# A change to a kernel

A Trainium2 kernel in raw Bass. Each change is traced through the code before it is run; then its result is given, and at the end why.

## The inputs

From the reference program:

~~~python
kernel_name = 'mk_lm_tower_d1_tok_ids1024_r4_0fcf2e'
~~~

The reference program's inputs, by name, type and shape:

~~~text
x: int32 [8, 512]
L0_tok_emb: float32 [8000, 256]
L0_attn_Wk: float32 [256, 1024]
L0_attn_Wv: float32 [256, 1024]
L0_attn_Wo: float32 [1024, 256]
L0_attn_gate: float32 [16, 2]
L0_attn_freqs: float32 [16, 64]
L0_ffn_w1: float32 [1024, 256]
L0_ffn_conv_w: float32 [1024, 1, 3]
L0_ffn_conv_b: float32 [1024]
L0_ffn_w2: float32 [256, 1024]
~~~

## The kernel

This version passes the check below. Parts that the changes do not touch are left out, as marked.

~~~python
from contextlib import ExitStack
import numpy as np
import concourse.bass as bass
from concourse import mybir
F32 = mybir.dt.float32
F16 = mybir.dt.float16
I32 = mybir.dt.int32
U32 = mybir.dt.uint32
ALU = mybir.AluOpType
ACT = mybir.ActivationFunctionType
AX = mybir.AxisListType
P = 128
SEQS, T, D, C = 8, 512, 256, 1024
VOCAB = 8000
TT = T // P
CT = C // P
DT = D // P
ROWS = SEQS * TT
GROUPS = 4
GC = CT // GROUPS
ROUND = 1.5 * 2.0**23
UNIT = 64.0
ROUND_UNIT = ROUND * UNIT
TURN = 2.0 * np.pi
PHASE = 10.0
KEY_SCALE = float(np.float32(PHASE * UNIT / TURN))
SIN_SCALE = float(np.nextafter(np.float32(TURN / UNIT), np.float32(0)))
TURN_HI = np.floor(TURN * 2**12) / 2**12
TURN_LO = float(np.float32(TURN - TURN_HI))
INV_TURN = float(np.float32(1 / TURN))
PI_DOWN = float(np.nextafter(np.float32(np.pi), np.float32(0)))
HALF_PI = float(np.float32(np.pi / 2))
Q16 = 1536.0
LN_EPS = 1e-5
QUANT_EPS = 1e-5
KEYS = 3
def key_buffer(j):
    return j % KEYS
def key_before(j):
    return max(i for i in range(j - CT, j) if i % CT % KEYS == j % KEYS)
UP = {3: (0, 1, 2), 4: (3, 4, 5), 5: (6, 7, None)}
def up_tiles(j, ffn):
    return UP.get(j, (None,) * 3) if ffn else (None,) * 3
def upto(b, j, per=CT):
    return b * per + (j + 1)
def wait_for(eng, sem, count):
    if isinstance(count, int) and count <= 0:
        return
    eng.wait_ge(sem, count)
def build(nc, tokens, emb, w_key, w_value, w_out, small, w_up, w_down, shape_consts, out):
    with ExitStack() as ctx:
        def sb(name, shape, dt=F32):
            return ctx.enter_context(nc.sbuf_tensor(name, shape, dt))
        def ps(name, shape, dt=F32):
            return ctx.enter_context(nc.psum_tensor(name, shape, dt))
        def sem(name):
            return ctx.enter_context(nc.semaphore(name))
# ... lines 58 to 66 left out
        taps = sb("taps", [P, CT * 3])
# ... lines 68 to 70 left out
        up_w = sb("up_w", [P, DT, C], F16)
# ... lines 72 to 89 left out
        norm2 = sb("norm2", [P, TT, 2])
        rstd2 = sb("rstd2", [P, 2, TT])
        offset2 = sb("offset2", [P, 2, TT])
        aggregate_go = sb("aggregate_go", [P, 1])
        h2 = sb("h2", [P, TT, D])
        x_norm = sb("x_norm", [P, TT, D])
        x_parts = sb("x_parts", [P, 2, DT, T], F16)
        xq_parts = sb("xq_parts", [P, 2, DT, T], F16)
# ... lines 98 to 101 left out
        rot = [sb(f"rot{i}", [P, 4, T]) for i in range(2)]
        att = [sb(f"att{i}", [P, T]) for i in range(2)]
        hid = sb("hid", [P, CT, T])
        hid_q = [sb(f"hid_q{i}", [P, C], F16) for i in range(2)]
        hid_qt = [sb(f"hid_qt{i}", [P, CT, P], F16) for i in range(2)]
        sqrt_diags = sb("sqrt_diags", [P, TT, P])
        amax = sb("amax", [P, TT])
        x_unscale = sb("x_unscale", [P, TT])
        x_scale = sb("x_scale", [P, TT])
        hmax = sb("hmax", [P, TT])
        h_unscale = sb("h_unscale", [P, TT])
# ... lines 113 to 116 left out
        w_scale = sb("w_scale", [P, 2])
        key_stage = prod[0][:, :, :].rearrange("p a t -> p (a t)")
        value_stage = prod[1][:, :, :].rearrange("p a t -> p (a t)")
        mem_flat = [m[:, :, :].rearrange("p a t -> p (a t)") for m in mem]
        up_stage = mem_flat[0][:, 0:DT * C]
        down_stage = mem_flat[1][:, 0:CT * D]
        pos_row = h2[:, 0:2, :].rearrange("p a d -> p (a d)")
        ones = att[0][:, 0:P]
        angles = [rotor[:, g * GC:(g + 1) * GC, 0, :] for g in range(GROUPS)]
        turns = [hid[:, g * GC:(g + 1) * GC, :] for g in range(GROUPS)]
        uv_ps = ps("uv_ps", [P, 2 * T])
        u_ps, v_ps = uv_ps[:, 0:T], uv_ps[:, T:2 * T]
        o_ps = ps("o_ps", [P, TT, D])
        turn_ps = ps("turn_ps", [P, 2 * T])
        hp = [ps(f"hp{i}", [P, T]) for i in range(2)]
        turned_hid = [turn_ps[:, :], uv_ps[:, :]]
        qt_ps = [hp[0][:, :].bitcast(F16), o_ps[:, 0:2, :].rearrange("p a d -> p (a d)").bitcast(F16)]
        down_ps = [hp[1][:, 0:D], o_ps[:, 2, :]]
        def buffer(p, i, buffers):
            return buffers[i % 2 if isinstance(p, int) and p == SEQS - 1 else 0]
        idx_in, key_in, value_in, out_w_in = sem("idx_in"), sem("key_in"), sem("value_in"), sem("out_w_in")
        up_in, down_in, small_in = sem("up_in"), sem("down_in"), sem("small_in")
        encoded = [sem("encoded_first"), sem("encoded_second"), sem("encoded_others")]
        gathered = [sem("gathered_first"), sem("gathered_second"), sem("gathered_others")]
        consts_set, idents_cleared, idents_set = sem("consts_set"), sem("idents_cleared"), sem("idents_set")
        pos_set, pos_ready, angle_ready, turns_rounded, turns_ready = (
            sem("pos_set"), sem("pos_ready"), sem("angle_ready"), sem("turns_rounded"), sem("turns_ready"))
        angle_step, rotor_abs, rotor_ready = sem("angle_step"), sem("rotor_abs"), sem("rotor_ready")
        key_hi, value_hi, weights_split = sem("key_hi"), sem("value_hi"), sem("weights_split")
        abs_summed, abs_total, w_step, ternary, colsum_ready, colsum_set = (
            sem("abs_summed"), sem("abs_total"), sem("w_step"), sem("ternary"), sem("colsum_ready"), sem("colsum_set"))
        zeros_set = sem("zeros_set")
        stats1_ready, norm1_ready, rstd1_step = sem("stats1_ready"), sem("norm1_ready"), sem("rstd1_step")
        x_ready, xt_ready, x_hi, x_rest, x_lo = (
            sem("x_ready"), sem("xt_ready"), sem("x_hi"), sem("x_rest"), sem("x_lo"))
        u_ready, v_ready, round_ready, frac_ready = sem("u_ready"), sem("v_ready"), sem("round_ready"), sem("frac_ready")
        whole_ready = sem("whole_ready")
        abs_ready, trig_ready, prod_ready = sem("abs_ready"), sem("trig_ready"), sem("prod_ready")
        scanned, filled, post_ready, pair_ready, att_ready, out_done = (
            sem("scanned"), sem("filled"), sem("post_ready"), sem("pair_ready"), sem("att_ready"), sem("out_done"))
        roots_set = sem("roots_set")
        h2_ready, stats2_ready, norm2_ready, rstd2_step = (
            sem("h2_ready"), sem("stats2_ready"), sem("norm2_ready"), sem("rstd2_step"))
        x2_ready, quant_step, xq_ready, xqt_ready, xq_hi, xq_rest, xq_lo = (
            sem("x2_ready"), sem("quant_step"), sem("xq_ready"), sem("xqt_ready"), sem("xq_hi"), sem("xq_rest"),
            sem("xq_lo"))
        up_ready, mid_ready, left_ready, conv_ready, hid_ready = (
            sem("up_ready"), sem("mid_ready"), sem("left_ready"), sem("conv_ready"), sem("hid_ready"))
        ht_ready, hscale_step, outscale_ready, hq_ready, qt_ready, qt_copied, down_ready, y_ready = (
            sem("ht_ready"), sem("hscale_step"), sem("outscale_ready"), sem("hq_ready"), sem("qt_ready"),
            sem("qt_copied"), sem("down_ready"), sem("y_ready"))
        out_bank, last_pair, last_turned = sem("out_bank"), sem("last_pair"), sem("last_turned")
        stored = sem("stored")
        def h_tile(b, i, n=1):
            return h[:, bass.ds((b * TT + i) * D, n * D)]
        block = ctx.enter_context(nc.Block())
        @block.sync
        def _(sp):
# ... lines 175 to 189 left out
            def store(b):
                wait_for(sp, y_ready, upto(b, TT - 1, TT))
                sp.dma_start(out[:, bass.ds(b * TT * D, TT * D)], h_tile(b, 0, TT)).then_inc(stored, 16)
            with sp.Fori(0, SEQS) as b:
                store(b)
            sp.wait_ge(stored, 16 * SEQS)
        @block.gpsimd
        def _(pool):
# ... lines 198 to 200 left out
            pool.memset(minus_ident16[:, :], 0.0).then_inc(idents_cleared, 1)
            pool.iota(hid[:, CT - 1, :].bitcast(I32), pattern=[[1, T]], base=0, channel_multiplier=0).then_inc(pos_set, 1)
            def gather(b):
                part = min(b, 2)
                if b <= 2:
                    pool.wait_ge(encoded[part], 16)
                for i in range(b * TT, (b + 1) * TT):
                    pool.indirect_dma_start(
                        out=h[:, i * D:(i + 1) * D], out_offset=None, in_=emb,
                        in_offset=bass.IndirectOffsetOnAxis(ap=idx[:, i:i + 1].bitcast(U32), axis=0),
                        bounds_check=VOCAB - 1, oob_is_err=True, compute_op=ALU.add).then_inc(gathered[part], 16)
            def rsqrt(norm, rstd, step, base):
                shifted, result = rstd[:, 0, :], rstd[:, 1, :]
                pool.tensor_tensor(shifted, norm[:, :, 1], c_eps[:, :], ALU.add).then_inc(step, 1)
                wait_for(pool, step, base + 1)
                pool.tensor_tensor(result, shifted, c_minus_half[:, :], ALU.pow).then_inc(step, 1)
            def scales(norm, rstd, offset, step, base):
                rsqrt(norm, rstd, step, base)
                minus_mean, result = offset[:, 0, :], offset[:, 1, :]
                pool.tensor_tensor(minus_mean, norm[:, :, 0], c_minus_one[:, :], ALU.mult).then_inc(step, 1)
                wait_for(pool, step, base + 3)
                pool.tensor_tensor(result, minus_mean, rstd[:, 1, :], ALU.mult).then_inc(step, 1)
            def norm1_scales(b):
                wait_for(pool, norm1_ready, b + 1)
                wait_for(pool, x_ready, b)
                scales(norm1, rstd1, offset1, rstd1_step, b * 4)
            def norm2_scales(p):
                wait_for(pool, norm2_ready, p + 1)
                scales(norm2, rstd2, offset2, rstd2_step, p * 4)
# ... lines 230 to 239 left out
            def fill(b, j):
                wait_for(pool, scanned, upto(b, j))
                m, q = mem[j % 2], prod[j % 2]
                pool.tensor_tensor(m[:, :, 1:T + 1:2], m[:, :, 0:T:2], q[:, :, 0:T:2], ALU.add).then_inc(filled, 1)
            def add_parts(b, j):
                wait_for(pool, post_ready, upto(b, j))
                r = rot[j % 2]
                pool.tensor_tensor(r[:, 0:2, :], r[:, 0:2, :], r[:, 2:4, :], ALU.add).then_inc(pair_ready, 1)
                wait_for(pool, pair_ready, upto(b, j))
                wait_for(pool, out_done, upto(b, j - 2))
                pool.tensor_tensor(att[j % 2][:, :], r[:, 0, :], r[:, 1, :], ALU.add).then_inc(att_ready, 1)
            def sequence(b, ffn, more):
                for j in range(CT):
                    if ffn and j == 0:
                        add_parts(b - 1, CT - 1)
                    fill(b, j)
                    if ffn and j == 1:
                        norm2_scales(b - 1)
                    if more and j == 1:
                        norm1_scales(b + 1)
                    if j > 0:
                        add_parts(b, j - 1)
# ... lines 262 to 267 left out
        def _(act):
            act.preload_act_table_set("silu_and_others")
            act.wait_ge(pos_set, 1)
            act.activation(pos_row[:, :], hid[:, CT - 1, :].bitcast(I32), ACT.Copy).then_inc(pos_ready, 1)
            act.wait_ge(small_in, 16)
            act.wait_ge(pos_ready, 1)
            for g in range(GROUPS):
# ... lines 275 to 277 left out
                act.wait_ge(angle_ready, g + 1)
                act.activation(turns[g], angles[g], ACT.Copy, scale=INV_TURN, bias=ROUND).then_inc(turns_rounded, 1)
                act.wait_ge(turns_rounded, g + 1)
                act.activation(turns[g], turns[g], ACT.Copy, bias=-ROUND).then_inc(turns_ready, 1)
            act.wait_ge(key_in, 16)
            act.activation(key_w[:, 0, :, :].rearrange("p k c -> p (k c)"), key_stage, ACT.Copy,
                           scale=KEY_SCALE).then_inc(key_hi, 1)
            def turns_again(g):
                act.wait_ge(angle_step, 2 * (g + 1))
                act.activation(turns[g], angles[g], ACT.Copy, scale=INV_TURN, bias=ROUND).then_inc(turns_rounded, 1)
                act.wait_ge(turns_rounded, GROUPS + g + 1)
                act.activation(turns[g], turns[g], ACT.Copy, bias=-ROUND).then_inc(turns_ready, 1)
            act.wait_ge(zeros_set, 1)
            def rotor_trig(g):
                act.wait_ge(angle_step, 2 * GROUPS + 2 * (g + 1))
                act.activation(turns[g], angles[g], ACT.Abs).then_inc(rotor_abs, 1)
                act.activation(rotor[:, g * GC:(g + 1) * GC, 1, :], angles[g], ACT.Sin).then_inc(rotor_abs, 1)
                act.wait_ge(rotor_abs, 2 * g + 2)
                act.activation(angles[g], turns[g], ACT.Sin, bias=half_pi[:, :], scale=-1.0).then_inc(rotor_ready, 1)
            def normalise(b):
                for i in range(TT):
                    x = act.activation(x_norm[:, i, :], h_tile(b, i), ACT.Identity, scale=rstd1[:, 1, i:i + 1],
                                       bias=offset1[:, 1, i:i + 1])
                x.then_inc(x_ready, 1)
            def split_high(b, k):
                wait_for(act, xt_ready, upto(b, k, DT))
                if k == 0:
                    wait_for(act, v_ready, upto(b, -1))
                act.activation(x_parts[:, 0, k, :], uv_ps[:, k * T:(k + 1) * T], ACT.Copy).then_inc(x_hi, 1)
            def split_low(b, k):
                wait_for(act, x_rest, upto(b, k, DT))
                act.activation(x_parts[:, 1, k, :], uv_ps[:, k * T:(k + 1) * T], ACT.Copy).then_inc(x_lo, 1)
            def residual(p):
                final = isinstance(p, int) and p == SEQS - 1
                wait_for(act, scanned, upto(p, CT - 1) if final else upto(p + 1, 0))
                if not final:
                    wait_for(act, out_done, upto(p, CT - 1))
                for i in range(TT):
                    if final and i % 2 == 0:
                        act.wait_ge(out_bank, i // 2 + 1)
                    r = act.activation(h2[:, i, :], o_ps[:, i, :], ACT.Copy, scale=inv_sqrt[:, i:i + 1])
                r.then_inc(h2_ready, 1)
            def normalise2(p):
                wait_for(act, rstd2_step, (p + 1) * 4)
                for i in range(TT):
                    x = act.activation(x_norm[:, i, :], h2[:, i, :], ACT.Identity, scale=rstd2[:, 1, i:i + 1],
                                       bias=offset2[:, 1, i:i + 1])
                x.then_inc(x2_ready, 1)
            def round_x(p):
                wait_for(act, quant_step, p * 4 + 3)
                for i in range(TT):
                    x = act.activation(x_norm[:, i, :], x_norm[:, i, :], ACT.Copy, scale=x_scale[:, i:i + 1], bias=ROUND)
                x.then_inc(quant_step, 1)
            def split_xq_high(p):
                wait_for(act, xqt_ready, p + 1)
                act.activation(xq_parts[:, 0, :, :].rearrange("p k t -> p (k t)"), turn_ps[:, :], ACT.Copy).then_inc(xq_hi, 1)
            def split_xq_low(p):
                wait_for(act, xq_rest, p + 1)
                act.activation(xq_parts[:, 1, :, :].rearrange("p k t -> p (k t)"), turn_ps[:, :], ACT.Copy).then_inc(xq_lo, 1)
            def round_phase(b, j):
                wait_for(act, u_ready, upto(b, j))
                wait_for(act, frac_ready, upto(b, j - 1))
                act.activation(whole[:, :], u_ps[:, :], ACT.Copy, bias=ROUND_UNIT).then_inc(round_ready, 1)
                wait_for(act, round_ready, upto(b, j))
                act.activation(whole[:, :], whole[:, :], ACT.Copy, bias=-ROUND_UNIT).then_inc(whole_ready, 1)
            def trig(b, j):
                k = key[key_buffer(j)]
                wait_for(act, post_ready, upto(b, key_before(j)))
                wait_for(act, frac_ready, upto(b, j))
                act.activation(k[:, 0, 1:T + 1], u_ps[:, :], ACT.Abs).then_inc(abs_ready, 1)
                act.activation(k[:, 1, 1:T + 1], u_ps[:, :], ACT.Sin, scale=SIN_SCALE)
                wait_for(act, abs_ready, upto(b, j))
                act.activation(k[:, 0, 1:T + 1], k[:, 0, 1:T + 1], ACT.Sin, bias=half_pi[:, :],
                               scale=-SIN_SCALE).then_inc(trig_ready, 1)
            def conv_mid(p, i):
                wait_for(act, up_ready, upto(p, i))
                act.activation(hid[:, i, :], hp[i % 2][:, :], ACT.Copy, scale=taps[:, 3 * i + 1:3 * i + 2]).then_inc(mid_ready, 1)
            def silu(p, i):
                wait_for(act, conv_ready, upto(p, i))
                act.activation(hid[:, i, :], hid[:, i, :], ACT.Silu, bias=bias[:, i:i + 1]).then_inc(hid_ready, 1)
            def quantise(p, i):
                wait_for(act, hscale_step, upto(p, i, TT) * 3)
                if i >= 2:
                    wait_for(act, qt_ready, upto(p, i - 2, TT))
                act.activation(hid_q[i % 2][:, :], buffer(p, i, turned_hid), ACT.Copy, bias=Q16,
                               scale=h_scale[:, i:i + 1]).then_inc(hq_ready, 1)
            def copy_qt(p, i):
                wait_for(act, qt_ready, upto(p, i, TT))
                if i >= 2:
                    wait_for(act, down_ready, upto(p, i - 2, TT))
                act.activation(hid_qt[i % 2][:, :, :].rearrange("p c t -> p (c t)"), buffer(p, i, qt_ps),
                               ACT.Copy).then_inc(qt_copied, 1)
            def sequence(b, ffn, more):
                p = b - 1
                for j in range(CT):
# ... lines 373 to 375 left out
                    if ffn and j == 6:
                        copy_qt(p, 0)
                        quantise(p, 1)
                    if more and j == 3:
                        wait_for(act, rstd1_step, (b + 2) * 4)
                    if j < CT - 1:
# ... lines 382 to 384 left out
                        if ffn and j == 2:
                            round_x(p)
                        if before_third is not None:
                            silu(p, before_third)
# ... lines 389 to 438 left out
            act.wait_ge(value_in, 16)
            act.activation(value_w[:, 0, :, :].rearrange("p k c -> p (k c)"), value_stage, ACT.Copy,
                           scale=UNIT).then_inc(value_hi, 1)
            turns_again(2)
            turns_again(3)
            rotor_trig(0)
            round_phase(0, 0)
            trig(0, 0)
            act.wait_ge(out_w_in, 32)
            act.wait_ge(idents_set, 4)
            for i in range(TT):
                d = act.activation(sqrt_diags[:, i, :], ident[:, :], ACT.Copy, scale=unit_sqrt[:, i:i + 1])
            d.then_inc(roots_set, 1)
            act.wait_ge(colsum_ready, 1)
            act.activation(down_colsum[:, :], hp[1][0:1, 0:D], ACT.Copy).then_inc(colsum_set, 1)
            sequence(0, False, True)
            with act.Fori(1, SEQS - 1) as b:
                sequence(b, True, True)
            sequence(SEQS - 1, True, False)
            last = SEQS - 1
            residual(last)
            normalise2(last)
            round_x(last)
            for k in range(DT):
                act.wait_ge(last_turned, k + 1)
                act.activation(xq_parts[:, 0, k, :], turn_ps[:, k * T:(k + 1) * T], ACT.Copy).then_inc(xq_hi, 1)
            for i in range(CT):
                conv_mid(last, i)
                if i:
                    silu(last, i - 1)
            silu(last, CT - 1)
            quantise(last, 0)
            for i in range(1, TT):
                quantise(last, i)
                copy_qt(last, i - 1)
            copy_qt(last, TT - 1)
        @block.tensor
        def _(pe):
            pe.wait_ge(zeros_set, 1)
            pe.wait_ge(abs_summed, 2)
            pe.matmul(hp[0][:, 0:2], ones, abs_sum[:, :], start=True, stop=True).then_inc(abs_total, 1)
            pe.wait_ge(idents_set, 4)
            def turn_half(dest, k):
                for i in range(TT):
                    tr = pe.matmul(dest[:, k * T + i * P:k * T + (i + 1) * P], x_norm[:, i, k * P:(k + 1) * P],
                                   ident[:, :], is_transpose=True, start=i == 0, stop=False, skip_group_check=True)
                return tr
            def take_off(dest, parts, k):
                return pe.matmul(dest[:, k * T:(k + 1) * T], minus_ident16[:, :], parts[:, 0, k, :], start=False,
                                 stop=True, skip_group_check=True)
            def turn_tokens(b, k):
                if k == 0:
                    wait_for(pe, x_ready, b + 1)
                    wait_for(pe, trig_ready, upto(b, -1))
                else:
                    wait_for(pe, prod_ready, upto(b, -1))
                turn_half(uv_ps, k).then_inc(xt_ready, 1)
            def take_off_high(b, k):
                wait_for(pe, x_hi, upto(b, k, DT))
                take_off(uv_ps, x_parts, k).then_inc(x_rest, 1)
            def project(ps_tile, weights, j, signal, more=False):
                n = 0
                for w, x in ((0, 0), (1, 0), (0, 1)):
                    for k in range(DT):
                        mm = pe.matmul(ps_tile[:, :], weights[:, w, k, j * P:(j + 1) * P], x_parts[:, x, k, :],
                                       start=n == 0, stop=n == 3 * DT - 1 and not more,
                                       skip_group_check=more)
                        n += 1
                mm.then_inc(signal, 1)
            def project_key(b, j):
                if j == 0:
                    wait_for(pe, x_lo, upto(b, -1, DT) + DT)
                wait_for(pe, trig_ready, upto(b, j - 1))
                project(u_ps, key_w, j, u_ready, more=True)
            def project_value(b, j):
                wait_for(pe, prod_ready, upto(b, j - 1))
                project(v_ps, value_w, j, v_ready)
            def drop_turns(b, j):
                wait_for(pe, whole_ready, upto(b, j))
                pe.matmul(u_ps[:, :], minus_ident[:, :], whole[:, :], start=False, stop=True,
                          skip_group_check=True).then_inc(frac_ready, 1)
            def weigh_residual(b):
                wait_for(pe, h2_ready, b)
                for i in range(TT):
                    pe.matmul(o_ps[:, i, :], sqrt_diags[:, i, :], h_tile(b, i), start=i % 2 == 0, stop=False,
                              skip_group_check=True)
            def project_out(b, j):
                wait_for(pe, att_ready, upto(b, j))
                for i in range(TT):
                    mm = pe.matmul(o_ps[:, i, :], att[j % 2][:, i * P:(i + 1) * P], out_w[:, j, :],
                                   start=False, stop=j == CT - 1, skip_group_check=True)
                    if isinstance(b, int) and b == SEQS - 1 and j == CT - 1 and i % 2 == 1:
                        mm.then_inc(out_bank, 1)
                if not (isinstance(b, int) and b == SEQS - 1 and j == CT - 1):
                    mm.then_inc(out_done, 1)
            def turn_xq(p):
                wait_for(pe, xq_ready, p + 1)
                turn_half(turn_ps, 0)
                turn_half(turn_ps, 1).then_inc(xqt_ready, 1)
            def take_off_xq(p):
                wait_for(pe, xq_hi, p + 1)
                take_off(turn_ps, xq_parts, 0)
                take_off(turn_ps, xq_parts, 1).then_inc(xq_rest, 1)
            def up(p, i):
                if i == 0:
                    wait_for(pe, xq_lo, p + (DT if isinstance(p, int) and p == SEQS - 1 else 1))
                if i >= 2:
                    wait_for(pe, conv_ready, upto(p, i - 2))
                for x in range(2):
                    for k in range(DT):
                        mm = pe.matmul(hp[i % 2][:, :], up_w[:, k, i * P:(i + 1) * P], xq_parts[:, x, k, :],
                                       start=x == 0 and k == 0, stop=x == 1 and k == DT - 1)
                mm.then_inc(up_ready, 1)
            def turn_hid(p, i):
                two = isinstance(p, int) and p == SEQS - 1
                if i == 0:
                    wait_for(pe, hid_ready, upto(p, CT - 1))
                elif not two:
                    wait_for(pe, hq_ready, upto(p, i - 1, TT))
                elif i >= 2:
                    wait_for(pe, hq_ready, upto(p, i - 2, TT))
                for c in range(CT):
                    tr = pe.transpose(buffer(p, i, turned_hid)[:, c * P:(c + 1) * P], hid[:, c, i * P:(i + 1) * P],
                                      ident[:, :])
                tr.then_inc(ht_ready, 1)
            def turn_q(p, i):
                two = isinstance(p, int) and p == SEQS - 1
                wait_for(pe, hq_ready, upto(p, i, TT))
                if i >= (2 if two else 1):
                    wait_for(pe, qt_copied, upto(p, i - (2 if two else 1), TT))
                for c in range(CT):
                    tr = pe.transpose(buffer(p, i, qt_ps)[:, c * P:(c + 1) * P], hid_q[i % 2][:, c * P:(c + 1) * P],
                                      ident16[:, :])
                tr.then_inc(qt_ready, 1)
            def down(p, i):
                two = isinstance(p, int) and p == SEQS - 1
                wait_for(pe, qt_copied, upto(p, i, TT))
                if i == 0:
                    wait_for(pe, conv_ready, upto(p, CT - 1))
                elif not two or i >= 2:
                    wait_for(pe, y_ready, upto(p, i - (2 if two else 1), TT))
                for c in range(CT):
                    pe.matmul(buffer(p, i, down_ps), hid_qt[i % 2][:, c, :], down_w[:, c, :], start=c == 0, stop=False)
                pe.matmul(buffer(p, i, down_ps), minus_q16[:, :], down_colsum[:, :], start=False,
                          stop=True).then_inc(down_ready, 1)
            def sequence(b, ffn, more):
                p = b - 1
                for j in range(CT):
                    _, second, third = up_tiles(j, ffn)
                    next_first = up_tiles(j + 1, ffn)[0]
                    if ffn and j == 6:
                        turn_hid(p, 1)
                        turn_q(p, 0)
                    if j < CT - 1:
                        project_key(b, j + 1)
                        if second is not None:
                            up(p, second)
                        project_value(b, j + 1)
                        if ffn and j == 6:
                            down(p, 0)
                        drop_turns(b, j + 1)
                        if j == 2:
                            weigh_residual(b)
                        if ffn and j == 2:
                            turn_xq(p)
                            take_off_xq(p)
                    else:
                        if ffn:
                            turn_hid(p, 3)
                        if more:
                            turn_tokens(b + 1, 0)
                        if ffn:
                            turn_q(p, 2)
                        if more:
                            take_off_high(b + 1, 0)
                            turn_tokens(b + 1, 1)
                            take_off_high(b + 1, 1)
                        if ffn:
                            down(p, 2)
                        if more:
                            project_key(b + 1, 0)
                        if ffn:
                            turn_q(p, 3)
                        if more:
                            project_value(b + 1, 0)
                            drop_turns(b + 1, 0)
                        if ffn:
                            down(p, 3)
                    if third is not None:
                        up(p, third)
                    if ffn and j == 6:
                        turn_hid(p, 2)
                        turn_q(p, 1)
                    if ffn and j == 5:
                        turn_hid(p, 0)
                    if j >= 2:
                        project_out(b, j - 2)
                    elif ffn and j == 0:
                        project_out(p, CT - 2)
                        project_out(p, CT - 1)
                    if next_first is not None:
                        up(p, next_first)
                    if ffn and j == 6:
                        down(p, 1)
# ... lines 643 to 651 left out
            for c in range(CT):
                mm = pe.matmul(hp[1][0:1, 0:D], ones16[:, :], down_w[:, c, :], start=c == 0, stop=c == CT - 1)
            mm.then_inc(colsum_ready, 1)
            pe.wait_ge(out_w_in, 32)
            pe.wait_ge(roots_set, 1)
# ... lines 657 to 677 left out
        def _(dve):
# ... lines 679 to 700 left out
            def subtract_turns(g, n, parts):
                dve.wait_ge(turns_ready, n + 1)
                for k, part in enumerate(parts):
                    if k:
                        dve.wait_ge(angle_step, 2 * n + k)
                    dve.scalar_tensor_tensor(angles[g], turns[g], -part, angles[g], ALU.mult, ALU.add).then_inc(angle_step, 1)
            def subtract_again(g):
                subtract_turns(g, GROUPS + g, (TURN,))
                dve.wait_ge(angle_step, 2 * (GROUPS + g) + 1)
                dve.tensor_scalar(angles[g], angles[g], PI_DOWN, -PI_DOWN, ALU.min, ALU.max).then_inc(angle_step, 1)
            def split_weights(w, stage, scale, high):
                dve.wait_ge(high, 1)
                dve.scalar_tensor_tensor(w[:, 1, :, :].rearrange("p k c -> p (k c)"), stage, scale,
                                         w[:, 0, :, :].rearrange("p k c -> p (k c)"), ALU.mult,
                                         ALU.subtract).then_inc(weights_split, 1)
            subtract_turns(0, 0, (TURN_HI, TURN_LO))
            dve.wait_ge(up_in, 16)
            dve.tensor_reduce(abs_sum[:, 0:1], up_stage, AX.X, ALU.add, apply_absolute_value=True).then_inc(abs_summed, 1)
            subtract_turns(1, 1, (TURN_HI, TURN_LO))
            statistics(0)
# ... lines 721 to 724 left out
            dve.wait_ge(down_in, 16)
            dve.tensor_reduce(abs_sum[:, 1:2], down_stage, AX.X, ALU.add, apply_absolute_value=True).then_inc(abs_summed, 1)
            dve.wait_ge(abs_total, 1)
            dve.tensor_scalar(w_mean[:, :], hp[0][:, 0:2], 1.0 / (C * D), QUANT_EPS, ALU.mult, ALU.max).then_inc(w_step, 1)
            dve.wait_ge(w_step, 1)
            dve.reciprocal(w_scale[:, :], w_mean[:, :]).then_inc(w_step, 1)
            dve.tensor_scalar(taps[:, :], taps_in, w_mean[:, 0:1], None, ALU.mult)
            dve.wait_ge(w_step, 2)
            for n, stage in enumerate((up_stage, down_stage)):
                dve.tensor_scalar(stage, stage, w_scale[:, n:n + 1], 1.0, ALU.mult, ALU.min).then_inc(w_step, 1)
            for n, stage in enumerate((up_stage, down_stage)):
                dve.wait_ge(w_step, 3 + n)
                dve.tensor_scalar(stage, stage, -1.0, ROUND, ALU.max, ALU.add).then_inc(w_step, 1)
            subtract_again(1)
            for n, (stage, w) in enumerate(((up_stage, up_w[:, :, :].rearrange("p k c -> p (k c)")),
                                            (down_stage, down_w[:, :, :].rearrange("p c d -> p (c d)")))):
                dve.wait_ge(w_step, 5 + n)
                dve.tensor_scalar(w, stage, ROUND, None, ALU.subtract).then_inc(ternary, 1)
            split_weights(value_w, value_stage, UNIT, value_hi)
            dve.wait_ge(ternary, 2)
# ... lines 745 to 748 left out
            def products(b, j):
                q, k = prod[j % 2], key[key_buffer(j)]
                if isinstance(b, int) and b == 0 and j % GC == 0:
                    dve.wait_ge(rotor_ready, j // GC + 1)
                v = v_ps[:, :].rearrange("p (a t) -> p a t", a=1).broadcast_to([P, 2, T])
                wait_for(dve, v_ready, upto(b, j))
                wait_for(dve, filled, upto(b, j - 2))
                dve.tensor_tensor(q[:, 0:2, :], v, rotor[:, j, :, :], ALU.mult)
                wait_for(dve, trig_ready, upto(b, j))
                dve.tensor_tensor(q[:, 2:4, :], v, k[:, :, 0:T], ALU.mult).then_inc(prod_ready, 1)
            def scans(b, j):
                q, m = prod[j % 2], mem[j % 2]
                wait_for(dve, prod_ready, upto(b, j))
                wait_for(dve, post_ready, upto(b, j - 2))
                for s in range(4):
                    r = dve.tensor_tensor_scan(m[:, s, 2:T + 2:2], q[:, s, 0:T:2], q[:, s, 1:T:2], 0.0, ALU.add, ALU.add)
                r.then_inc(scanned, 1)
            def rotate_back(b, j):
                m, k = mem[j % 2], key[key_buffer(j)]
                wait_for(dve, filled, upto(b, j))
                wait_for(dve, att_ready, upto(b, j - 2))
                r = rot[j % 2]
                dve.scalar_tensor_tensor(r[:, 0:2, :], m[:, 0:2, 1:T + 1], gate[:, j, 0:1], rotor[:, j, :, :],
                                         ALU.mult, ALU.mult)
                dve.scalar_tensor_tensor(r[:, 2:4, :], m[:, 2:4, 1:T + 1], gate[:, j, 1:2], k[:, :, 1:T + 1],
                                         ALU.mult, ALU.mult).then_inc(post_ready, 1)
            def statistics2(p):
                wait_for(dve, h2_ready, p + 1)
                for i in range(TT):
                    r = dve.bn_stats(stats2[:, i, :], h2[:, i, :])
                r.then_inc(stats2_ready, 1)
                wait_for(dve, stats2_ready, p + 1)
                dve.memset(aggregate_go[:, :], 0.0)
                for i in range(TT):
                    r = dve.bn_aggr(norm2[:, i, :], stats2[:, i, :])
                r.then_inc(norm2_ready, 1)
            def scale_x(p):
                wait_for(dve, x2_ready, p + 1)
                dve.tensor_reduce(amax[:, :], x_norm[:, :, :], AX.X, ALU.max, apply_absolute_value=True).then_inc(quant_step, 1)
                wait_for(dve, quant_step, p * 4 + 1)
                dve.tensor_scalar(x_unscale[:, :], amax[:, :], QUANT_EPS, 1.0 / 127.0, ALU.max, ALU.mult).then_inc(quant_step, 1)
                wait_for(dve, quant_step, p * 4 + 2)
                dve.reciprocal(x_scale[:, :], x_unscale[:, :]).then_inc(quant_step, 1)
            def unscale_x(p):
                wait_for(dve, quant_step, p * 4 + 4)
                for i in range(TT):
                    r = dve.tensor_scalar(x_norm[:, i, :], x_norm[:, i, :], ROUND, x_unscale[:, i:i + 1], ALU.subtract, ALU.mult)
                r.then_inc(xq_ready, 1)
            def side_taps(p, i):
                wait_for(dve, mid_ready, upto(p, i))
                dve.scalar_tensor_tensor(hid[:, i, 1:T], hp[i % 2][:, 0:T - 1], taps[:, 3 * i:3 * i + 1], hid[:, i, 1:T],
                                         ALU.mult, ALU.add).then_inc(left_ready, 1)
                wait_for(dve, left_ready, upto(p, i))
                dve.scalar_tensor_tensor(hid[:, i, 0:T - 1], hp[i % 2][:, 1:T], taps[:, 3 * i + 2:3 * i + 3],
                                         hid[:, i, 0:T - 1], ALU.mult, ALU.add).then_inc(conv_ready, 1)
            def hid_scale(p, i):
                n = (p * TT + i) * 3
                wait_for(dve, ht_ready, upto(p, i, TT))
                dve.tensor_reduce(hmax[:, i:i + 1], buffer(p, i, turned_hid), AX.X, ALU.max,
                                  apply_absolute_value=True).then_inc(hscale_step, 1)
                wait_for(dve, hscale_step, n + 1)
                dve.tensor_scalar(h_unscale[:, i:i + 1], hmax[:, i:i + 1], QUANT_EPS, 1.0 / 127.0, ALU.max,
                                  ALU.mult).then_inc(hscale_step, 1)
                wait_for(dve, hscale_step, n + 2)
                dve.reciprocal(h_scale[:, i:i + 1], h_unscale[:, i:i + 1]).then_inc(hscale_step, 1)
                dve.tensor_scalar(out_scale[:, i:i + 1], h_unscale[:, i:i + 1], w_mean[:, 1:2], None,
                                  ALU.mult).then_inc(outscale_ready, 1)
            def finish(p, i):
                wait_for(dve, outscale_ready, upto(p, i, TT))
                wait_for(dve, down_ready, upto(p, i, TT))
                dve.scalar_tensor_tensor(h_tile(p, i), buffer(p, i, down_ps), out_scale[:, i:i + 1], h2[:, i, :], ALU.mult,
                                         ALU.add).then_inc(y_ready, 1)
            def sequence(b, ffn, more):
                p = b - 1
                for j in range(CT):
                    first, second, third = up_tiles(j, ffn)
                    if j > 0 or not ffn:
                        products(b, j)
                    if ffn and j == 2:
                        scale_x(p)
                    if first is not None and j > 3:
                        side_taps(p, first)
                    if ffn and j == 6:
                        hid_scale(p, 1)
                    if ffn and j == 7:
                        finish(p, 1)
                        hid_scale(p, 3)
                    scans(b, j)
                    if ffn and j == 2:
                        unscale_x(p)
                    if first is not None and j == 3:
                        side_taps(p, first)
                    if second is not None:
                        side_taps(p, second)
                    if ffn and j == 1:
                        statistics2(p)
                    if more and j == 0:
                        statistics(b + 1)
                    if j > 0:
                        rotate_back(b, j - 1)
                    if ffn and j == 6:
                        finish(p, 0)
                    if third is not None:
                        side_taps(p, third)
                    if ffn and j == 5:
                        hid_scale(p, 0)
                    if ffn and j == 6:
                        hid_scale(p, 2)
                    if ffn and j == 7:
                        finish(p, 2)
                    if j == 7 and more:
                        rotate_back(b, CT - 1)
                        products(b + 1, 0)
                    if ffn and j == 7:
                        finish(p, 3)
            sequence(0, False, True)
            dve.wait_ge(gathered[2], 16 * TT * (SEQS - 2))
            with dve.Fori(1, SEQS - 1) as b:
                sequence(b, True, True)
            sequence(SEQS - 1, True, False)
            last = SEQS - 1
            rotate_back(last, CT - 1)
            dve.wait_ge(post_ready, upto(last, CT - 1))
            r = rot[(CT - 1) % 2]
            dve.tensor_tensor(r[:, 0:2, :], r[:, 0:2, :], r[:, 2:4, :], ALU.add).then_inc(last_pair, 1)
            dve.wait_ge(last_pair, 1)
            dve.wait_ge(att_ready, upto(last, CT - 2))
            dve.wait_ge(out_done, upto(last, CT - 3))
            dve.tensor_tensor(att[(CT - 1) % 2][:, :], r[:, 0, :], r[:, 1, :], ALU.add).then_inc(att_ready, 1)
            statistics2(last)
            scale_x(last)
            unscale_x(last)
            for k in range(DT):
                dve.wait_ge(xq_hi, last + 1 + k)
                dve.tensor_tensor(xq_parts[:, 1, k, :], turn_ps[:, k * T:(k + 1) * T], xq_parts[:, 0, k, :],
                                  ALU.subtract).then_inc(xq_lo, 1)
            for i in range(CT):
                side_taps(last, i)
            hid_scale(last, 0)
            hid_scale(last, 1)
            for i in range(TT):
                if i < TT - 2:
                    hid_scale(last, i + 2)
                finish(last, i)
def shape_constants():
    pos = np.arange(T, dtype=np.float32)[:, None]
    i = np.arange(D)
    denom = np.power(np.float32(10000.0), (2 * (i // 2)).astype(np.float32) / np.float32(D)).astype(np.float32)
    angle = (pos / denom).astype(np.float32)
    enc = np.where(i % 2 == 0, np.sin(angle), np.cos(angle)).astype(np.float32)
    enc = enc.reshape(TT, P, D).transpose(1, 0, 2).reshape(P, TT * D)
    inv = (1.0 / (UNIT * np.sqrt(np.arange(1, T + 1, dtype=np.float64)))).astype(np.float32).reshape(TT, P).T
    root = (1.0 / inv.astype(np.float64)).astype(np.float32)
    return np.ascontiguousarray(np.concatenate([enc, inv, root], axis=1))
def kernel(x, L0_tok_emb, L0_attn_Wk, L0_attn_Wv, L0_attn_Wo, L0_attn_gate, L0_attn_freqs, L0_ffn_w1,
           L0_ffn_conv_w, L0_ffn_conv_b, L0_ffn_w2):
    import concourse.bacc as bacc
    from concourse.bass_utils import run_bass_kernel_spmd
    def rows_to_partitions(a, tiles):
        a = np.asarray(a)
        return a.reshape(tiles, P, -1).transpose(1, 0, 2).reshape(P, -1)
    head = C // np.asarray(L0_attn_freqs).shape[0]
    small = np.concatenate([
# ... lines 912 to 914 left out
        rows_to_partitions(np.asarray(L0_ffn_conv_b).reshape(C, 1), CT)], axis=1)
# ... lines 916 to 928 left out
    args = [nc.dram_tensor(k, v.shape, mybir.dt.from_np(v.dtype), kind="ExternalInput").ap() for k, v in arrays.items()]
    result = nc.dram_tensor("result", (P, ROWS * D), F32, kind="ExternalOutput").ap()
# ... lines 931 to 935 left out
~~~

## The check

Each version is built for the chip and then run in the instruction-level simulator with its race detector on. The run must end, and the outputs must be finite and agree with the reference within bounds. A version can fail by a data race, a semaphore race, a deadlock, NaN or inf, wrong values, a read of memory that it has not written, or a refusal by the build. The simulator fills memory that was never written with NaN and refuses most reads of bytes that still belong to an earlier tile.

## Change 1, to the kernel above

~~~diff
--- before.py
+++ after.py
@@ -132,6 +132,10 @@
         turned_hid = [turn_ps[:, :], uv_ps[:, :]]
         qt_ps = [hp[0][:, :].bitcast(F16), o_ps[:, 0:2, :].rearrange("p a d -> p (a d)").bitcast(F16)]
         down_ps = [hp[1][:, 0:D], o_ps[:, 2, :]]
+        def up_ps(p, i):
+            if isinstance(p, int) and p == SEQS - 1:
+                return (hp[0], hp[1], u_ps, v_ps)[i % 4][:, :]
+            return hp[i % 2][:, :]
         def buffer(p, i, buffers):
             return buffers[i % 2 if isinstance(p, int) and p == SEQS - 1 else 0]
         idx_in, key_in, value_in, out_w_in = sem("idx_in"), sem("key_in"), sem("value_in"), sem("out_w_in")
@@ -309,8 +313,10 @@
                 act.activation(x_parts[:, 1, k, :], uv_ps[:, k * T:(k + 1) * T], ACT.Copy).then_inc(x_lo, 1)
             def residual(p):
                 final = isinstance(p, int) and p == SEQS - 1
-                wait_for(act, scanned, upto(p, CT - 1) if final else upto(p + 1, 0))
-                if not final:
+                if final:
+                    act.wait_ge(y_ready, p * TT)
+                else:
+                    wait_for(act, scanned, upto(p + 1, 0))
                     wait_for(act, out_done, upto(p, CT - 1))
                 for i in range(TT):
                     if final and i % 2 == 0:
@@ -351,7 +357,7 @@
                                scale=-SIN_SCALE).then_inc(trig_ready, 1)
             def conv_mid(p, i):
                 wait_for(act, up_ready, upto(p, i))
-                act.activation(hid[:, i, :], hp[i % 2][:, :], ACT.Copy, scale=taps[:, 3 * i + 1:3 * i + 2]).then_inc(mid_ready, 1)
+                act.activation(hid[:, i, :], up_ps(p, i), ACT.Copy, scale=taps[:, 3 * i + 1:3 * i + 2]).then_inc(mid_ready, 1)
             def silu(p, i):
                 wait_for(act, conv_ready, upto(p, i))
                 act.activation(hid[:, i, :], hid[:, i, :], ACT.Silu, bias=bias[:, i:i + 1]).then_inc(hid_ready, 1)
@@ -457,8 +463,6 @@
             sequence(SEQS - 1, True, False)
             last = SEQS - 1
             residual(last)
-            normalise2(last)
-            round_x(last)
             for k in range(DT):
                 act.wait_ge(last_turned, k + 1)
                 act.activation(xq_parts[:, 0, k, :], turn_ps[:, k * T:(k + 1) * T], ACT.Copy).then_inc(xq_hi, 1)
@@ -542,11 +546,12 @@
             def up(p, i):
                 if i == 0:
                     wait_for(pe, xq_lo, p + (DT if isinstance(p, int) and p == SEQS - 1 else 1))
-                if i >= 2:
-                    wait_for(pe, conv_ready, upto(p, i - 2))
+                buffers = 4 if isinstance(p, int) and p == SEQS - 1 else 2
+                if i >= buffers:
+                    wait_for(pe, conv_ready, upto(p, i - buffers))
                 for x in range(2):
                     for k in range(DT):
-                        mm = pe.matmul(hp[i % 2][:, :], up_w[:, k, i * P:(i + 1) * P], xq_parts[:, x, k, :],
+                        mm = pe.matmul(up_ps(p, i), up_w[:, k, i * P:(i + 1) * P], xq_parts[:, x, k, :],
                                        start=x == 0 and k == 0, stop=x == 1 and k == DT - 1)
                 mm.then_inc(up_ready, 1)
             def turn_hid(p, i):
@@ -796,10 +801,10 @@
                 r.then_inc(xq_ready, 1)
             def side_taps(p, i):
                 wait_for(dve, mid_ready, upto(p, i))
-                dve.scalar_tensor_tensor(hid[:, i, 1:T], hp[i % 2][:, 0:T - 1], taps[:, 3 * i:3 * i + 1], hid[:, i, 1:T],
+                dve.scalar_tensor_tensor(hid[:, i, 1:T], up_ps(p, i)[:, 0:T - 1], taps[:, 3 * i:3 * i + 1], hid[:, i, 1:T],
                                          ALU.mult, ALU.add).then_inc(left_ready, 1)
                 wait_for(dve, left_ready, upto(p, i))
-                dve.scalar_tensor_tensor(hid[:, i, 0:T - 1], hp[i % 2][:, 1:T], taps[:, 3 * i + 2:3 * i + 3],
+                dve.scalar_tensor_tensor(hid[:, i, 0:T - 1], up_ps(p, i)[:, 1:T], taps[:, 3 * i + 2:3 * i + 3],
                                          hid[:, i, 0:T - 1], ALU.mult, ALU.add).then_inc(conv_ready, 1)
             def hid_scale(p, i):
                 n = (p * TT + i) * 3
@@ -818,6 +823,15 @@
                 wait_for(dve, down_ready, upto(p, i, TT))
                 dve.scalar_tensor_tensor(h_tile(p, i), buffer(p, i, down_ps), out_scale[:, i:i + 1], h2[:, i, :], ALU.mult,
                                          ALU.add).then_inc(y_ready, 1)
+            def last_sums(last):
+                rotate_back(last, CT - 1)
+                dve.wait_ge(post_ready, upto(last, CT - 1))
+                r = rot[(CT - 1) % 2]
+                dve.tensor_tensor(r[:, 0:2, :], r[:, 0:2, :], r[:, 2:4, :], ALU.add).then_inc(last_pair, 1)
+                dve.wait_ge(last_pair, 1)
+                dve.wait_ge(att_ready, upto(last, CT - 2))
+                dve.wait_ge(out_done, upto(last, CT - 3))
+                dve.tensor_tensor(att[(CT - 1) % 2][:, :], r[:, 0, :], r[:, 1, :], ALU.add).then_inc(att_ready, 1)
             def sequence(b, ffn, more):
                 p = b - 1
                 for j in range(CT):
@@ -859,6 +873,8 @@
                     if j == 7 and more:
                         rotate_back(b, CT - 1)
                         products(b + 1, 0)
+                    if j == 7 and not more:
+                        last_sums(b)
                     if ffn and j == 7:
                         finish(p, 3)
             sequence(0, False, True)
@@ -867,16 +883,17 @@
                 sequence(b, True, True)
             sequence(SEQS - 1, True, False)
             last = SEQS - 1
-            rotate_back(last, CT - 1)
-            dve.wait_ge(post_ready, upto(last, CT - 1))
-            r = rot[(CT - 1) % 2]
-            dve.tensor_tensor(r[:, 0:2, :], r[:, 0:2, :], r[:, 2:4, :], ALU.add).then_inc(last_pair, 1)
-            dve.wait_ge(last_pair, 1)
-            dve.wait_ge(att_ready, upto(last, CT - 2))
-            dve.wait_ge(out_done, upto(last, CT - 3))
-            dve.tensor_tensor(att[(CT - 1) % 2][:, :], r[:, 0, :], r[:, 1, :], ALU.add).then_inc(att_ready, 1)
             statistics2(last)
+            dve.wait_ge(rstd2_step, last * 4 + 2)
+            for i in range(TT):
+                r = dve.tensor_scalar(x_norm[:, i, :], h2[:, i, :], norm2[:, i, 0:1], rstd2[:, 1, i:i + 1],
+                                      ALU.subtract, ALU.mult)
+            r.then_inc(x2_ready, 1)
             scale_x(last)
+            dve.wait_ge(quant_step, last * 4 + 3)
+            for i in range(TT):
+                r = dve.tensor_scalar(x_norm[:, i, :], x_norm[:, i, :], x_scale[:, i:i + 1], ROUND, ALU.mult, ALU.add)
+            r.then_inc(quant_step, 1)
             unscale_x(last)
             for k in range(DT):
                 dve.wait_ge(xq_hi, last + 1 + k)
~~~

### Trace

1. The hunks in order.
   - `up_ps`: for p = 7, up tile i uses hp[0], hp[1], u_ps, v_ps by i % 4; otherwise hp[i % 2].
   - `residual`: the final case waits `y_ready >= p * TT` instead of `scanned`.
   - `conv_mid`: reads `up_ps(p, i)`.
   - ScalarE tail: `normalise2(last)` and `round_x(last)` are removed.
   - `up`: writes `up_ps`, with reuse distance 4 for p = 7.
   - `side_taps`: both reads go through `up_ps`.
   - `last_sums`: the old tail block, now a function, called at j == 7 of the last sequence before `finish(p, 3)`.
   - VectorE tail: the block is removed there, and normalise and round move to VectorE (x_norm, norm2, rstd2, x_scale, x2_ready, quant_step).

2. Banks of `up_ps`. Each of hp[0], hp[1], u_ps, v_ps is 512 fp32, one 2 KiB bank. The operands already are access patterns (`u_ps[:, :]`), and slicing one again, as in `up_ps(p, i)[:, 0:T - 1]`, matches `up_stage = mem_flat[0][:, 0:DT * C]`. Each VectorE instruction in `side_taps` still has one PSUM tensor input. Legal.

3. Could up(7,2) overwrite u_ps, or up(7,3) overwrite v_ps, while their last attention readers run? up(7,0) waits `xq_lo` >= 7 + 2 = 9. VectorE raises the final `xq_lo` after its whole sequence, hence after products(7,7), the reader of v_ps. That products call waited `trig_ready` 64, which ScalarE raises after both u_ps reads of trig(7,7); its second multiply depends on that. Both old reads are therefore finished. The previous accumulation in u_ps ended at `drop_turns` and that in v_ps at `project_value`; each new group starts with start=True, which clears its own bank only.

4. Reuse by fours, with conv_ready at 56 from p = 0..6. up(7,0..3) take four different banks with no conv wait. up(7,4) waits upto(7,0) = 57, up(7,5) 58 and up(7,7) 60. conv_ready 57 follows both side_taps reads of tile 0, and side_taps waited `mid_ready`, raised by conv_mid's read. While TensorE writes tile i+1, readers are on other banks. The two readers of one bank are ordered: side_taps waits mid_ready, then left_ready.

5. Does the alias `turned_hid[1]` = uv_ps collide with tiles 2, 3, 6, 7? turn_hid(7,0) waits hid_ready 64. silu(7,7) raises it after conv_ready 64, and that follows every side_taps. turn_hid(7,1) comes behind it on TensorE, so uv_ps is free. Old contents of hp: copy_qt(6,3) precedes down(6,3), which precedes finish(6,3); VectorE runs that before `xq_lo` 9. Also closed.

6. Does `last_sums` before finish(6,3) deadlock? rotate_back(7,7) needs filled 64, and scans(7,7) has already been issued. It needs att_ready 62, from GpSimd at its j = 6. Next come att_ready 63, from add_parts(7,6), which needs out_done 61, and out_done 62 itself, from project_out(7,5). TensorE issues that at j = 7 behind down(6,3), which waits qt_copied 28 and y_ready upto(6,2) = 27. finish(6,2) comes before last_sums, so 27 is reachable. turn_q(6,3) needs hq_ready 28, whose scale hid_scale(6,3) is issued earlier at j = 7. Nothing in this chain waits for y_ready 28. The ScalarE j = 7 lines are left out, but the change leaves their order untouched, and ScalarE meets the new wait only in residual(last), after its sequence.

7. The early attention sum brings project_out(7,7) and out_bank forward, so residual(last) could write h2 while finish(6,3) still reads it. Formerly finish(6,3) lay in front of att_ready 64, so out_bank ordered it. Now `act.wait_ge(y_ready, p * TT)` is 7 * 4 = 28, reached only when finish(6,3), the 28th increment, has completed. finish(7,0), which would make 29, itself depends on this residual. This wait also covers the removed `scanned` wait, since VectorE is strict FIFO and the scans come earlier. o_ps reads still wait out_bank 1 and 2, one per bank.

8. New VectorE normalise. rstd2_step starts at 28 for p = 7: shifted makes 29, pow 30, minus_mean 31, result 32. The wait is `last * 4 + 2` = 30. Could minus_mean supply the 30th before pow completes? The Trainium skill's GPSIMD page says each core takes its next instruction when its share of the previous one is finished, and an instruction completes when all eight cores are done; the minus_mean completion therefore cannot precede pow's. The two later GpSimd operations write offset2 and only read norm2 and rstd2, so the overlap is read against read. norm2 itself was written by bn_aggr, and norm2_ready 8 led to the awaited increments. The GpSimd tail call is left out, but the old normalise2(last) needed 32 from it.

9. x_norm's previous users: turn_xq(6) on TensorE led through xqt_ready, xq_hi, xq_rest, xq_lo, up, conv_mid and mid_ready to side_taps(6,0) on VectorE, so the new writes are ordered. h2 was awaited by `h2_ready` 8 in statistics2. The value (h2 - mean) * rstd equals the former scale and bias form up to rounding.

10. Counts. x2_ready goes 7 to 8, now by VectorE; the seventh, by ScalarE, was awaited by scale_x(6). scale_x(last) waits 8. quant_step goes 29, 30, 31; the new wait is 28 + 3 = 31, so x_scale is complete; the round makes 32, and unscale_x waits 28 + 4 = 32. Only the last of four instructions increments, and VectorE is FIFO. scale then ROUND as mult, add rounds twice where ScalarE used one fused operation; only values near a half step could differ, by one quantisation unit, which is small against the check's purpose.

11. ScalarE after the removal goes from residual(last) to `last_turned`. That is raised by TensorE after turning x_norm; the raising lines are left out, but xq_ready still comes from unscale_x. Nothing else waited on the removed instructions except x2_ready and quant_step, both supplied in step 10.

12. Forecast: no fault found. The riskiest access is residual(last) writing h2 beside finish(6,3), closed by `act.wait_ge(y_ready, p * TT)`; the partial rstd2 wait is next, closed by GpSimd's completion order. A pass is expected.

Verdict before the run: it passes the check (chance of passing: 88 in 100).

### Result

The version passed the check.

## Why change 1 passed

A near version failed with a data race:

~~~text
RaceCondition: Single-core race (core 0)
WRITE(h2) without proper synchronization with prior op READ(h2) which is DVE instruction #999, but this WRITE is only synchronized with DVE instructions through #998.
Prior Instruction I-3157 : DVE TensorScalarPtr wait:S[down_ready]>=28 out=[dt.float32@h_set+6912:[[8192, 128], [1, 256]]] in=[dt.float32@hp1_set:[[512, 128], [1, 256]], dt.float32@out_scale_set+3:[[4, 128], [1, 1]], dt.float32@h2_set+768:[[1024, 128], [1, 256]]] op0=AluOpType.mult reverse0=False op1=AluOpType.add reverse1=False apply_transpose=False is_tensor_scalar_addr=False is_scalar_tensor_tensor=True is_tensor_tensor_scan=False negate_second_output=False  update:S[y_ready]++1
[cut]
~~~

From that version to this one:

~~~diff
--- before.py
+++ after.py
@@ -314,6 +314,8 @@
             def residual(p):
                 final = isinstance(p, int) and p == SEQS - 1
-                wait_for(act, scanned, upto(p, CT - 1) if final else upto(p + 1, 0))
-                if not final:
+                if final:
+                    act.wait_ge(y_ready, p * TT)
+                else:
+                    wait_for(act, scanned, upto(p + 1, 0))
                     wait_for(act, out_done, upto(p, CT - 1))
                 for i in range(TT):
~~~

The weakest place is `residual(last)` on ScalarE, which rewrites all four tiles of `h2` and, without a wait that covers it, could do so while `finish(6, 3)` on VectorE still reads `h2[:, 3, :]`. Before the change the last attention sum stood after `finish(p, 3)` on VectorE, so `att_ready` 64, and through it `out_bank`, could not be raised until that read was over. The change calls `last_sums(b)` in front of `finish(p, 3)`, and `out_bank` no longer says anything about it.

`act.wait_ge(y_ready, p * TT)` restores the order: 7 * 4 = 28, and the 28th increment comes from `finish(6, 3)` itself.

The near version kept the wait on `scanned`, upto(7, 7) = 64, which VectorE reaches before that finish. Its message names the pair's read: I-3157 waits `down_ready` >= 28, reads `h2_set+768` (tile 3 of 256 columns) and updates `y_ready`. The write to `h2` was synchronized with VectorE only through #998, and the read is #999.

The rule is in the code and the message: a write on one engine needs a wait that covers the other engine's last read. The Trainium skill's overview agrees that engines run in parallel and meet only through semaphores.

The trace in hindsight. The forecast was right. Step 7 decided it: it found the `h2` overlap, computed 28 and named finish(6,3) as the 28th increment; the near run confirms the overlap with that finish, and the count follows from the code. Recounted: `rstd2_step` starts at 28 and 30 is the pow result; `quant_step` 31 and 32, `conv_ready` 57 to 60 and `xq_lo` 9 agree with the printed lines. Steps 6, 8 and 11 rest partly on left-out lines: ScalarE's j = 7 work, GpSimd's tail call of `norm2_scales` and the raiser of `last_turned`. The pass settles for the simulator that these lines supply the waits, and that the changed rounding stays within bounds. It settles nothing about the chip, which was not run.

To carry over. When a producer block is moved ahead of another instruction on its queue, list what the later engine learned from the old position, and check that a new wait counts the skipped instruction's own increment, as `y_ready` 28 does for the last `h2` read, or that of a later compute instruction on the same engine, as `att_ready` 64 was before the change.
